# A change to a kernel

A Trainium2 kernel in raw Bass. Each change is traced through the code before it is run; then its result is given, and at the end why.

## The inputs

The reference program's inputs, by name, type and shape:

~~~text
x: float32 [16, 256, 128]
ctx_768: float32 [16, 64, 96]
L0_attn_Wq: float32 [128, 128]
L0_attn_bq: float32 [128]
L0_attn_Wk: float32 [128, 128]
L0_attn_bk: float32 [128]
L0_attn_Wv: float32 [128, 128]
L0_attn_bv: float32 [128]
L0_attn_Wo: float32 [128, 128]
L0_attn_bo: float32 [128]
L0_xattn_Wq: float32 [128, 128]
L0_xattn_bq: float32 [128]
L0_xattn_Wk: float32 [96, 128]
L0_xattn_bk: float32 [128]
L0_xattn_Wv: float32 [96, 128]
L0_xattn_bv: float32 [128]
L0_xattn_W1: float32 [128, 256]
L0_xattn_b1: float32 [256]
L0_xattn_W2: float32 [256, 128]
L0_xattn_b2: float32 [128]
L0_ffn_router_w: float32 [16, 128]
L0_ffn_gate_up_w: float32 [16, 128, 256]
L0_ffn_down_w: float32 [16, 128, 128]
L0_ffn_shared_gate_w: float32 [256, 128]
L0_ffn_shared_up_w: float32 [256, 128]
L0_ffn_shared_down_w: float32 [128, 256]
~~~

## The kernel

This version passes the check below. Parts that the changes do not touch are left out, as marked.

~~~python
import numpy as np
import concourse.bass as bass
from concourse import mybir
from contextlib import ExitStack
F32 = mybir.dt.float32
BF16 = mybir.dt.bfloat16
I32 = mybir.dt.int32
U32 = mybir.dt.uint32
ACT = mybir.ActivationFunctionType
ALU = mybir.AluOpType
AX = mybir.AxisListType
B, S, E = 16, 256, 128
# ... lines 13 to 17 left out
NT = B * S // 128
NE, TOPK, ED, SD = 16, 2, 128, 256
CAP = B * S + 128
TILES = B * S * TOPK // 128 + NE
ROWS = B * S * TOPK
# ... lines 23 to 30 left out
assert sorted(G_ORDER) == GLOBALS
KEY_RUNS = [(f % BLOCK * NB + f // BLOCK, s % BLOCK * NB + s // BLOCK, c, a) for f, s, c, a in RUNS]
assert [k + s * i for k, s, c, _ in KEY_RUNS for i in range(c)] == [g % BLOCK * NB + g // BLOCK for g in G_ORDER]
# ... lines 34 to 59 left out
def shape_constants():
    p, t, k = np.arange(128)[:, None, None], np.arange(NT)[None, :, None], np.arange(TOPK)[None, None, :]
    row_of = ((t * 128 + p) * TOPK + k).reshape(128, NT * TOPK)
# ... lines 63 to 67 left out
def decoder(nc, t, out, phases="ABC"):
    ctx = ExitStack()
    with ctx:
# ... lines 71 to 80 left out
        s_ = Sems("self_")
        c_ = Sems("cross_")
        r_ = Sems("route_")
        e_ = Sems("expert_")
        h_ = Sems("shared_")
        g_ = Sems("gather_")
# ... lines 87 to 126 left out
        part = sb("part", [128, 3, 2 * S], BF16)
# ... lines 128 to 160 left out
        xn3 = [sb(f"xn3_{i}", [128, 2, TOPK, SLOT]) for i in range(3)]
        x3s = sb("x3s", [128, S])
        logits = sb("logits", [128, 2, NE])
        top8 = sb("top8", [128, NT, 8])
        topi = sb("topi", [128, 2, 8], U32)
        topf = sb("topf", [128, 2, TOPK])
        onehot = sb("onehot", [128, NT, TOPK, NE])
        both = sb("both", [128, 2, NE], BF16)
        counts = sb("counts", [128, 3, NE])
        rowpos = sb("rowpos", [128, 2, NE])
        slots = sb("slots", [128, 2 * TOPK])
        picked = sb("picked", [128, 2, TOPK, NE])
        sloti = [sb(f"sloti{i}", [128, 2 * TOPK], I32) for i in range(3)]
# ... lines 174 to 178 left out
        tile_row = sb("tile_row", [1, 2, 128], I32)
        gate = sb("gate", [128, NT * TOPK])
# ... lines 181 to 192 left out
                .rearrange("p (k c) -> p k c", c=E) for i in range(BACK)]
        CV_BANKS = (6, 4, 5, 7)
        PS = [ctx.enter_context(nc.psum_tensor(f"ps{i}", [128, 512], F32)) for i in range(8)]
        A0, A1, MISC = PS[0], PS[1], PS[7]
        P1, P2, OD = PS[2:4], PS[4:6], PS[6]
        ATT_SPREAD = MISC[:, 256:256 + S]
        TT, GU, YT = PS[0:2], PS[2:4], PS[4]
        SHARED_IN, SHARED_OUT = PS[5:7], PS[7]
        ck_scr = nc.dram_tensor("ck_scr", (NP, 2 * D, PAIRS, 2 * B * M), BF16, kind="Internal").ap()
# ... lines 202 to 212 stand in the diff
                    before(i)
# ... lines 214 to 220 stand in the diff
                    turn(i)
            else:
                for i in range(1, STEPS // TURNS):
                    turn(i)
            if most and before:
                before(STEPS // TURNS)
            for s in range(STEPS, STEPS + most):
                step(s, s // TURNS, s % TURNS)
        def due(m):
            return not isinstance(m, int) or 0 <= m < STEPS
# ... lines 231 to 251 left out
        def has(x):
            return not isinstance(x, int) or 0 <= x < B
# ... lines 254 to 256 left out
        CROSS = "B" in phases
# ... lines 258 to 268 left out
        def _(sp):
# ... lines 270 to 288 left out
            for i, name in enumerate(("gate", "up")):
                load(sh_rows[:, 2 * i:2 * i + 2, :], t[f"L0_ffn_shared_{name}_w"].rearrange("(k p) c -> p k c", p=128), "later")
            load(sh_rows[:, 4:6, :], t["L0_ffn_shared_down_w"].rearrange("p (k s) -> p k s", k=2), "later")
            def regroup_self(b, p):
                at_least(sp, s_("pair"), 4 * (b - 1))
                for k in range(3):
                    sp.wait_ge(s_("part"), 3 * b + k + 1)
                    for i in range(NP):
                        if Q_PART[i] == k > 0:
                            sp.dma_start(qs[p][16 * i:16 * i + 16, :, :], part[:, k, 0:S]).then_inc(s_("got"), 16)
                        if K_PART[i] == k:
                            for a in range(2):
                                sp.dma_start(kbd[p][16 * i + 8 * a:16 * i + 8 * a + 8, :, a, :, :].rearrange("r j k n -> r j (k n)"),
                                             part[64 * a:64 * a + 64, k, S:2 * S]).then_inc(s_("got"), 16)
# ... lines 303 to 318 left out
            def regroup_cross(b):
# ... lines 320 to 322 left out
                for k in range(3):
                    sp.wait_ge(c_("part"), 3 * b + k + 1)
                    for i in range(NP):
                        if Q_PART[i] == k:
                            sp.dma_start(cqs[b % 4][16 * i:16 * i + 16, :, :], part[:, k, S * (b % 2):S * (b % 2) + S]).then_inc(c_("got"), 16)
# ... lines 328 to 352 left out
            sp.wait_ge(e_("tile_row"), 1)
            first = []
            def load_first(i):
                first[:] = numbers(sp, tile_row[0:1, 0, bass.ds(RING * i, RING)], NE * CAP + 128 * (NE - 1))
# ... lines 357 to 367 left out
            def rows_back(b):
                got, base = (g_(f"got{b % 4}"), 0) if b % BACK < 4 else (e_(f"in{b % 4}"), 16 * (TILES // 4))
                sp.dma_start(yrow[b % BACK][:, :, :].rearrange("p (u k) c -> p u (k c)", k=TOPK),
                             ys[512 * b:512 * (b + 1), :].rearrange("(u p k) c -> p u (k c)", p=128, k=TOPK)).then_inc(got, 16)
# ... lines 372 to 375 left out
            for b in range(B):
                sp.wait_ge(g_("x_out"), b + 1)
# ... lines 378 to 382 left out
        def _(pool):
# ... lines 384 to 419 left out
            def self_body(b, p):
# ... lines 421 to 426 left out
                elif CROSS and b + 3 < B + 3:
# ... lines 428 to 454 left out
            g.tensor_copy(zero_rows[:, E:E + 2 * NE].bitcast(I32), row_of[:, NT * TOPK:]).then_inc(w_("set"), 1)
# ... lines 456 to 458 left out
            if "B" in phases:
                def send(b, n):
                    if n == 0:
                        wait_apart(pool, (r_("slot"), b + 1), (r_("named"), b + 1), (r_("twin"), b + 1))
                    pool.indirect_dma_start(xs, bass.IndirectOffsetOnAxis(sloti[b % 3][:, n:n + 1], 0),
                                            xn3[b % 3][:, n // TOPK, n % TOPK, :], None).then_inc(r_(f"sent{b % 3}"), 16)
                def route_slots(b, p, between=lambda: None):
# ... lines 466 to 470 left out
                    g.tensor_tensor(picked[:, :, :, :], onehot[:, bass.ds(2 * b, 2), :, :],
                                    rowpos[:, :, :].unsqueeze(2).to_broadcast([128, 2, TOPK, NE]), ALU.mult).then_inc(r_("picked"), 1)
# ... lines 473 to 481 left out
                def cross_body(b):
# ... lines 483 to 493 left out
                    elif b >= B:
# ... lines 495 to 499 left out
                for n in range(1, 2 * TOPK):
                    send(B - 3, n)
                for b in (B - 2, B - 1):
                    for n in range(2 * TOPK):
                        send(b, n)
            if "C" in phases:
                def rows_out(s, i, q):
                    wait_apart(pool, (e_("y"), s + 1))
                    for j in range(1 if s == STEPS - 1 else 2):
# ... lines 509 to 513 left out
        def _(dve):
# ... lines 515 to 519 left out
            def context_part(i):
# ... lines 521 to 524 left out
                elif i in (1, 2):
                    dve.wait_ge(w_("ckpart"), 1)
                    v.tensor_tensor(ckres[:, half], ck32[:, half], ckpart[:, 0, half], ALU.subtract).then_inc(w_("ckres"), 1)
                elif i == 3:
# ... lines 529 to 546 left out
            def cross_rest(b):
                r = slice(S * (b % 2), S * (b % 2) + S)
                dve.wait_ge(c_("part"), 3 * b + 1)
                v.tensor_tensor(res[:, 0:S], qk[b % 2][:, 0:S], part[:, 0, r], ALU.subtract).then_inc(c_("res"), 1)
            def cross_last_part(b):
                r = slice(S * (b % 2), S * (b % 2) + S)
                dve.wait_ge(c_("part"), 3 * b + 2)
                v.tensor_tensor(part[:, 2, r], res[:, 0:S], part[:, 1, r], ALU.subtract).then_inc(c_("part"), 1)
            def cross_spread(b):
                dve.wait_ge(c_("mT_ps"), b + 1)
                q = cqs[b % 4]
                v.tensor_copy(q[SHIFT:128, 0, :], P1[1][:, :].bitcast(BF16)[SHIFT:128, 0:S]).then_inc(c_("mT"), 1)
# ... lines 559 to 578 left out
            def self_rest(b, p):
                dve.wait_ge(s_("part"), 3 * b + 1)
                v.tensor_tensor(res[:, :], qk[p][:, :], part[:, 0, :], ALU.subtract).then_inc(s_("res"), 1)
            def self_last_part(b):
                dve.wait_ge(s_("part"), 3 * b + 2)
                v.tensor_tensor(part[:, 2, :], res[:, :], part[:, 1, :], ALU.subtract).then_inc(s_("part"), 1)
            def row_max(s, b, u, half):
                use = 4 * b + 2 * u + half
                dve.wait_ge(s("scores"), use + 1)
                bank = P1[half]
# ... lines 589 to 595 left out
            def shift_spread(s, b, p):
                dve.wait_ge(s("mT_ps"), b + 1)
                v.tensor_copy(qs[p][SHIFT:128, 0, :], P1[1][:, :].bitcast(BF16)[SHIFT:128, 0:S]).then_inc(s("mT"), 1)
# ... lines 599 to 606 left out
            def self_arrived(b):
                if isinstance(b, int) and b == 0:
                    dve.wait_ge(w_("x_first"), 16)
                elif isinstance(b, int) and b in (1, 3, 9):
# ... lines 611 to 621 left out
            def global_max(b):
                dve.wait_ge(s_("scores_g"), b + 1)
                v.tensor_reduce(nmaxg[:, :, :], P2[1][:, 0:2 * 128].rearrange("p (h k) -> p h k", k=NGLOB),
# ... lines 625 to 643 left out
                                same_head[:, ::D].unsqueeze(2).to_broadcast([128, H, NGLOB]), ALU.mult).then_inc(s_("gtmp"), 1)
            def global_rows(b):
                dve.wait_ge(s_("gtmp"), b + 1)
                dve.wait_ge(s_("attT"), b + 1)
                for first, step, n, to in RUNS:
                    last = v.tensor_reduce(attT[:, first:first + step * (n - 1) + 1:step],
                                           gtmp[:, :, to:to + n].rearrange("p h g -> p g h"), AX.X, ALU.add)
                last.then_inc(s_("att_all"), 1)
            def self_maxima(b, u, half):
# ... lines 653 to 666 stand in the diff
                    global_rows(b - 1)
                if CROSS and b == B:
                    cross_spread(0)
                if has(b + 3):
                    stats(s_, b + 3, self_arrived)
                elif CROSS and b + 3 < B + 3:
                    stats(c_, b + 3 - B, cross_arrived)
                if has(b):
                    global_query_sum(b)
# ... lines 676 to 681 left out
                if b in (6, 7):
                    bias_rows(b - 6)
                if has(b + 3):
                    normalise(s_, b + 3)
                elif CROSS and b + 3 < B + 3:
                    if b + 3 == B:
                        dve.wait_ge(s_("xT_ps"), B)
                    normalise(c_, b + 3 - B)
                if CROSS and b + 1 == B:
# ... lines 691 to 700 stand in the diff
                self_maxima(b + 1, 1, 1)
                if has(b + 1):
# ... lines 703 to 712 stand in the diff
                    dve.wait_ge(c_("nmax"), 4)
                    shift_rows(c_, 0, 0)
                    cross_last_part(1)
            def shift_rows_of_keys(p):
                for a in range(2):
                    v.tensor_copy(kbd[p][SHIFT:128, :, a, :, :].rearrange("r j k n -> r j (k n)"),
                                  held["shift_pair"][SHIFT:128].rearrange("p (j a) -> p j a", a=2)[:, :, a:a + 1].to_broadcast([32, PAIRS, S])).then_inc(w_("laid_out"), 1)
            for p in range(2):
                v.memset(kbd[p][0:KROWS, :, :, :, :], 0.0).then_inc(w_("laid_out"), 1)
# ... lines 722 to 731 left out
            self_last_part(0)
            normalise(s_, 1)
            shift_rows_of_keys(1)
            stats(s_, 2, self_arrived)
            for u in range(2):
                for half in range(2):
                    row_max(s_, 0, u, half)
            normalise(s_, 2)
            global_max(0)
# ... lines 741 to 747 stand in the diff
                    dve.wait_ge(h_("silu"), 2 * u + c + 1)
                    at_least(dve, h_("y_ps"), u)
                    v.tensor_tensor(shs[:, c, :], bank[:, :], sgs[:, c, :], ALU.mult).then_inc(h_("h"), 1)
                def shared_end(u, bank):
                    dve.wait_ge(h_("y_ps"), u + 1)
                    xu = X[:, bass.ds(4 * u, 4), :]
                    v.tensor_tensor(xu, bank[:, :].rearrange("p (t c) -> p t c", t=4), xu, ALU.add).then_inc(h_("x"), 1)
                def cross_reciprocal(b):
                    dve.wait_ge(c_("od"), 2 * b + 2)
# ... lines 757 to 775 left out
                def route_pick(b):
                    wait_apart(dve, (r_("logits"), b + 1))
                    for u in range(2):
                        v.max(top8[:, 2 * b + u, :], logits[:, u, :]).then_inc(r_("top"), 1)
                    for u in range(2):
                        wait_apart(dve, (r_("top"), 2 * b + u + 1))
                        v.max_index(topi[:, u, :], top8[:, 2 * b + u, :], logits[:, u, :]).then_inc(r_("topi"), 1)
                    dve.wait_ge(r_("topi"), 2 * b + 2)
                    v.tensor_copy(topf[:, :, :], topi[:, :, 0:TOPK]).then_inc(r_("topf"), 1)
                def route_marks(b):
                    dve.wait_ge(r_("topf"), b + 1)
                    for u in range(2):
                        v.tensor_tensor(onehot[:, bass.ds(2 * b + u, 1), :, :].squeeze(1), number.unsqueeze(1).to_broadcast([128, TOPK, NE]),
                                        topf[:, u, :].unsqueeze(2).to_broadcast([128, TOPK, NE]), ALU.is_equal).then_inc(r_("onehot"), 1)
                    dve.wait_ge(r_("onehot"), 2 * b + 2)
                    oh = onehot[:, bass.ds(2 * b, 2), :, :]
                    v.tensor_tensor(both[:, :, :], oh[:, :, 0, :], oh[:, :, 1, :], ALU.add).then_inc(r_("both"), 1)
                def cross_body(b):
# ... lines 794 to 805 left out
                    if has(b + 2):
                        cross_rest(b + 2)
# ... lines 808 to 813 left out
                    if has(b + 2):
                        cross_last_part(b + 2)
# ... lines 816 to 828 left out
                def route_slots(b, p):
# ... lines 830 to 836 left out
                    v.tensor_tensor(picked[:, :, :, :], onehot[:, bass.ds(2 * b, 2), :, :],
                                    rowpos[:, :, :].unsqueeze(2).to_broadcast([128, 2, TOPK, NE]), ALU.mult).then_inc(r_("picked"), 1)
# ... lines 839 to 843 left out
                def last_bodies():
# ... lines 845 to 852 left out
                    route_marks(B - 2)
                    route_normalise(B - 1)
                    route_slots(B - 2, (B - 2) % 2)
                    shared_gated(0, 0, P1[1])
                    route_pick(B - 1)
                    route_marks(B - 1)
                    shared_gated(0, 1, P2[1])
                    route_slots(B - 1, (B - 1) % 2)
                for b in range(B):
# ... lines 862 to 872 stand in the diff
                    step[0] += 1
                    ins.then_inc(r_("plan"), 1)
                    dve.wait_ge(r_("plan"), step[0])
                end = used[0]
                dve.wait_ge(r_("rowpos"), 2 * B)
                v.tensor_copy(tails[0:1, :], end[0:1, :]).then_inc(r_("tails"), 1)
                then(v.tensor_tensor(plan[:, COUNT, :], end[:, :], experts[:, NE:2 * NE], ALU.subtract))
                then(v.tensor_scalar(plani[:, 0, :], plan[:, COUNT, :], 127.0, None, ALU.add))
                then(v.tensor_scalar(plani[:, 1, :], plani[:, 0, :], 7, None, ALU.arith_shift_right))
                then(v.tensor_copy(plan[:, TL, :], plani[:, 1, :]))
                then(v.memset(plan[:, ONE, :], 1.0))
                then(v.tensor_tensor_scan(plan[:, CUM, :], plan[:, ONE, :], plan[:, TL, :], 0.0, ALU.mult, ALU.add))
                then(v.tensor_scalar(plan[:, MET, :], plan[:, CUM, :], experts[:, 2 * NE:2 * NE + 1], None, ALU.is_le))
                then(v.tensor_tensor(plan[:, AHEAD, :], plan[:, MET, :], plan[:, TL, :], ALU.mult))
                then(v.tensor_reduce(tile_of[:, 0:1], plan[:, MET, :], AX.X, ALU.add))
                then(v.tensor_reduce(tile_of[:, 1:2], plan[:, AHEAD, :], AX.X, ALU.add))
                then(v.tensor_tensor(tile_of[:, 2:3], experts[:, 2 * NE:2 * NE + 1], tile_of[:, 1:2], ALU.subtract))
                then(v.tensor_scalar(tile_of[:, 2:3], tile_of[:, 2:3], 128.0, None, ALU.mult))
                then(v.scalar_tensor_tensor(tile_of[:, 2:3], tile_of[:, 0:1], float(CAP), tile_of[:, 2:3], ALU.mult, ALU.add))
# ... lines 892 to 905 stand in the diff
                    up = GU[p][:, :].rearrange("p (j h) -> p j h", j=2)[:, :, ED:2 * ED]
                    v.tensor_tensor(eh[p][:, :, :], up, sg[p][:, :, :], ALU.mult).then_inc(e_("h"), 1)
                def evict(m, q, before):
                    dve.wait_ge(e_("y_ps"), m + 1)
                    at_least(dve, e_(f"out{q % 4}"), 32 * before)
                    v.tensor_copy(ey[q % 4][:, :, :], YT[:, 0:2 * E].rearrange("p (j c) -> p j c", j=2)).then_inc(e_("y"), 1)
                def step(s, i, q):
                    if due(s - 1):
                        gated(s - 1, (q + 1) % 2)
# ... lines 915 to 921 stand in the diff
                    if b in ALONE:
                        got, base = (g_(f"got{b % 4}"), 0) if b % BACK < 4 else (e_(f"in{b % 4}"), 16 * (TILES // 4))
                        dve.wait_ge(got, base + 16 * (b // BACK + 1))
                        for k in range(TOPK):
                            if k:
                                dve.wait_ge(g_("first"), b + 2 + ALONE.index(b))
                            for u in range(2):
                                last = v.scalar_tensor_tensor(xb[:, u, :], y[:, u, k, :], gate[:, 4 * b + 2 * u + k:4 * b + 2 * u + k + 1],
                                                              xb[:, u, :], ALU.mult, ALU.add)
                                if not k:
                                    last.then_inc(g_("first"), 1)
                        last.then_inc(g_("x_out"), 1)
                        return
                    dve.wait_ge(g_("scaled"), 2 * TOPK * (b + 1 - sum(a < b for a in ALONE)))
                    v.tensor_tensor(xb, xb, y[:, :, 0, :], ALU.add).then_inc(g_("first"), 1)
                    dve.wait_ge(g_("first"), b + 1 + sum(a < b for a in ALONE))
                    v.tensor_tensor(xb, xb, y[:, :, 1, :], ALU.add).then_inc(g_("x_out"), 1)
                dve.wait_ge(g_("gate_exp"), 1)
# ... lines 940 to 947 stand in the diff
            a_ = nc.scalar
            def context_loads():
                vec = lambda name: t[name].rearrange("(p o) -> p o", o=1)
                for dst, src in ((ctx_rows[:, :, :], t["ctx_768"].rearrange("b m c -> (b m) c").rearrange("(u p) c -> p u c", p=128)),
                                 (cols[:, 3:4], t["L0_xattn_bq"].rearrange("(j r) -> r j", j=PAIRS)),
                                 (cols[:, 4:5], t["L0_xattn_bk"].rearrange("(j r) -> r j", j=PAIRS)),
                                 (cols[:, 2:3], vec("L0_attn_bv")), (cols[:, 5:6], vec("L0_xattn_bv")),
                                 (cols[:, 6:8], t["L0_xattn_b1"].rearrange("(i p) -> p i", p=128)),
# ... lines 956 to 958 left out
            def context_columns():
                act.wait_ge(w_("setup_ps"), 1)
                for i in range(2):
                    a_.copy(ctxT[:, 512 * i:512 * i + 512], PS[2 + i][0:EC, :]).then_inc(w_("ctxT"), 1)
            def context_keys():
                act.wait_ge(w_("zeroed"), 2)
                for i in range(2):
                    act.wait_ge(w_("setup_ps"), 2 + i + 1)
                    for a in range(2):
                        h = slice(64 * a, 64 * a + 64)
                        a_.activation(ck32[h, 8 * i:8 * i + 8, a, :], PS[4 + i][h, :].rearrange("p (b k) -> p b k", k=M), ACT.Identity,
                                      bias=cols[h, 4:5]).then_inc(w_("ck32"), 1)
            def context_values():
                for i in range(4):
                    act.wait_ge(w_("setup_ps"), 4 + i + 1)
                    value_cells(a_, cvbd_all[:, 4 * i:4 * i + 4, :, :], PS[CV_BANKS[i]], w_("cv"))
            def context_rest():
                act.wait_ge(w_("setup_ps"), 9)
                a_.copy(rwT[:, :], PS[6][:, 384:384 + NE]).then_inc(w_("turned"), 1)
                for i in range(2):
                    a_.copy(shT[:, 3 * i:3 * i + 3, :], PS[(6, 4)[i]][:, 0:384].rearrange("p (i c) -> p i c", i=3)).then_inc(w_("turned"), 1)
            def self_columns(b):
# ... lines 981 to 983 left out
                a_.copy(xnT[:, :], A0[:, 0:S]).then_inc(s_("xnT"), 1)
            def self_first_part(b, p):
                act.wait_ge(s_("qk_ps"), 2 * b + 2)
                at_least(act, s_("kgqg"), 2 * b - 2)
                a_.activation(qk[p][:, 0:S], A0[:, 0:S], ACT.Identity, bias=cols[:, 0:1]).then_inc(s_("qk32"), 1)
                a_.activation(qk[p][:, S:2 * S].rearrange("p (k n) -> p n k", n=NB), A0[:, S:2 * S].rearrange("p (n k) -> p n k", n=NB),
# ... lines 990 to 992 left out
                a_.copy(part[:, 0, :], qk[p][:, :]).then_inc(s_("part"), 1)
                act.wait_ge(s_("part"), 3 * b + 1)
                at_least(act, s_("pair"), 4 * (b - 1))
                for i in range(NP):
                    if Q_PART[i] == 0:
                        act.dma_start(qs[p][16 * i:16 * i + 16, :, :], part[:, 0, 0:S]).then_inc(s_("got"), 16)
            def self_second_part(b):
                act.wait_ge(s_("res"), b + 1)
                a_.copy(part[:, 1, :], res[:, :]).then_inc(s_("part"), 1)
            def self_values(b, p, parities=(0, 1)):
                act.wait_ge(s_("values_ps"), b + 1)
                for a in parities:
                    for i in range(2):
                        src = A1[64 * i:64 * i + 64, 0:2 * E].rearrange("p (u g jj a d) -> p u g jj a d", u=2, jj=2, a=2, d=D)[:, :, :, :, a, :]
                        to = vbd[p][64 * a:64 * a + 64, i::2, :, :].rearrange("p u (g jj) c -> p u g (jj c)", jj=2)
                        for jj in range(2):
                            cell = jj * 48 + a * D
                            last = a_.copy(to[:, :, :, cell:cell + D], src[:, :, :, jj, :])
                    last.then_inc(s_("vbd"), 1)
            def self_rows(b, p):
                a_.copy(vtok[p][:, :, :], A1[:, 0:2 * E].rearrange("p (u c) -> p u c", u=2)).then_inc(s_("vtok"), 1)
            def exps(s, b, which):
                for i in which:
                    act.wait_ge(s("pair"), 4 * b + i + 1)
                    if i == 0 and s is s_:
                        at_least(act, s("od"), b)
                    elif s is c_:
# ... lines 1020 to 1022 left out
                    a_.activation(probs[:, 2 * i:2 * i + 2, :], P2[i % 2][:, :].rearrange("p (j q) -> p j q", j=2),
                                  ACT.Exp, scale=SCALE).then_inc(s("probs"), 1)
            def cross_start(b):
                act.wait_ge(c_("xT_ps"), b + 1)
                at_least(act, c_("q_ps"), b)
                a_.copy(xnT[:, :], A0[:, 0:S]).then_inc(c_("xnT"), 1)
            def cross_first_part(b):
                act.wait_ge(c_("q_ps"), b + 1)
                at_least(act, c_("res"), b - 1)
                a_.activation(qk[b % 2][:, 0:S], A0[:, 0:S], ACT.Identity, bias=cols[:, 3:4]).then_inc(c_("qk32"), 1)
# ... lines 1033 to 1035 left out
                at_least(act, c_("part"), 3 * b)
                act.wait_ge(c_("qk32"), b + 1)
                a_.copy(part[:, 0, S * (b % 2):S * (b % 2) + S], qk[b % 2][:, 0:S]).then_inc(c_("part"), 1)
            def cross_second_part(b):
                act.wait_ge(c_("res"), b + 1)
                a_.copy(part[:, 1, S * (b % 2):S * (b % 2) + S], res[:, 0:S]).then_inc(c_("part"), 1)
            def cross_hidden(b):
                act.wait_ge(c_("h_ps"), b + 1)
                at_least(act, c_("y_ps"), b)
                for i in range(2):
                    a_.activation(hT[:, i, :], MISC[:, i * S:(i + 1) * S], ACT.Relu, bias=cb1_[:, i:i + 1]).then_inc(c_("h"), 1)
            def global_query_exp(b):
                act.wait_ge(s_("gq_bias"), 2 * b + 2)
                at_least(act, s_("gq_T"), b)
                a_.activation(pgq[:, :].rearrange("p (n k) -> p k n", n=NB), MISC[:, 0:S].rearrange("p (k n) -> p k n", n=NB), ACT.Exp,
                              bias=gstat[:, 1:2], scale=SCALE, accum_out=gstat[:, 2:3]).then_inc(s_("gq_exp"), 1)
            def global_query_norm(b):
                act.wait_ge(s_("gq_rcp"), b + 1)
                a_.activation(pgq[:, :], pgq[:, :], ACT.Copy, scale=gstat[:, 3:4]).then_inc(s_("gq_norm"), 1)
            def global_exp(b):
                act.wait_ge(s_("gk_ps"), b + 1)
                at_least(act, s_("od"), b)
                a_.activation(probs_g[:, :], P2[0][:, 0:S], ACT.Exp, scale=SCALE).then_inc(s_("gexp"), 1)
            def global_query_turn(b):
                act.wait_ge(s_("gq_T"), b + 1)
                at_least(act, s_("gq_o"), b)
                a_.copy(pgqT[:, :, :], MISC[:, 0:256].rearrange("p (u c) -> p u c", u=2)).then_inc(s_("pgqT"), 1)
            def self_body(b, p):
# ... lines 1064 to 1066 left out
                elif CROSS:
# ... lines 1068 to 1071 left out
                elif CROSS and b + 2 < B + 2:
# ... lines 1073 to 1102 left out
            if "B" in phases:
                def route_turn(b):
                    act.wait_ge(r_("xT_ps"), b + 1)
                    at_least(act, r_("logit_ps"), b)
                    a_.copy(x3s[:, :], A1[:, 0:S]).then_inc(r_("xnT"), 1)
                    a_.copy(x3T[:, bass.ds(S * b, S)], A1[:, 0:S]).then_inc(r_("xnT"), 1)
                def route_twin(b):
                    act.wait_ge(r_("norm"), 2 * b + 2)
                    a_.copy(xn3[b % 3][:, :, 1, 0:E], xn3[b % 3][:, :, 0, 0:E]).then_inc(r_("twin"), 1)
                    a_.copy(xn3[b % 3][:, :, :, E:E + 1].rearrange("p u k o -> p (u k) o").bitcast(I32),
                            row_of[:, bass.ds(4 * b, 4)].unsqueeze(2)).then_inc(r_("named"), 1)
                def route_logits(b):
                    act.wait_ge(r_("logit_ps"), b + 1)
                    at_least(act, r_("topi"), 2 * b)
                    a_.copy(logits[:, :, :], A1[:, 0:2 * NE].rearrange("p (u e) -> p u e", e=NE)).then_inc(r_("logits"), 1)
                def route_counts(b):
                    act.wait_ge(r_("count_ps"), b + 1)
                    at_least(act, r_("rowpos"), 2 * b)
                    a_.copy(counts[:, :, :], A1[:, 0:3 * NE].rearrange("p (i e) -> p i e", e=NE)).then_inc(r_("counts"), 1)
                def shared_silu(u, c, bank):
                    act.wait_ge(h_("gu_ps"), 2 * u + c + 1)
                    at_least(act, h_("h"), 2 * (u - 1) + c + 1)
                    a_.activation(sgs[:, c, :], bank[:, :], ACT.Silu).then_inc(h_("silu"), 1)
                def cross_raw(b):
                    act.wait_ge(c_("od"), 2 * b + 2)
                    at_least(act, c_("attT"), b)
                    a_.copy(att_raw[:, :], OD[:, 0:S]).then_inc(c_("att_raw"), 1)
# ... lines 1130 to 1153 left out
                def last_bodies():
# ... lines 1155 to 1161 left out
                    shared_silu(0, 0, P1[0])
# ... lines 1163 to 1166 left out
                    shared_silu(0, 1, P2[0])
                    route_counts(B - 1)
                act.wait_ge(w_("bo_"), 2)
                for b in range(B):
                    cross_body(b)
                last_bodies()
            if "C" in phases:
                act.wait_ge(r_("tails"), 1)
                def clear_tails(i):
# ... lines 1176 to 1186 stand in the diff
                    at_least(act, e_("y_ps"), s - 4)
                    a, z = 0 if due(s) else 256, 512 if due(s - 3) else 256
                    a_.copy(turned[p][:, a:z], TT[p][:, a:z]).then_inc(e_("turned"), 1)
                def silu(m, p):
                    act.wait_ge(e_("gu_ps"), m + 1)
                    at_least(act, e_("h"), m - 1)
                    gates = GU[p][:, :].rearrange("p (j h) -> p j h", j=2)[:, :, 0:ED]
                    a_.activation(sg[p][:, :, :], gates, ACT.Silu).then_inc(e_("silu"), 1)
                def step(s, i, q):
                    if due(s) or due(s - 3):
# ... lines 1197 to 1208 stand in the diff
                    for i in range(2 * TOPK):
                        y = yrow[b % BACK][:, i:i + 1, :].squeeze(1)
                        a_.activation(y, y, ACT.Copy, scale=gate[:, 4 * b + i:4 * b + i + 1]).then_inc(g_("scaled"), 1)
                act.wait_ge(r_("plan"), PLANNED + 2)
                for b in range(B):
                    if b not in ALONE:
                        scaled(b)
        @block.tensor
        def _(pe):
# ... lines 1218 to 1233 left out
            def context_values():
                for i in range(4):
                    if CV_BANKS[i] == 7:
                        pe.wait_ge(w_("bo_"), 2)
                    elif CV_BANKS[i] < 6:
# ... lines 1239 to 1272 left out
            def self_scores(b, p, u, half):
# ... lines 1274 to 1278 left out
                for j in range(4):
                    for i in range(2):
                        n = 2 * u + i
                        last = mm(P1[half][64 * i:64 * i + 64, j * 128:(j + 1) * 128],
# ... lines 1283 to 1285 left out
            def self_global_scores(b, p):
                pe.wait_ge(s_("kgqg"), 2 * b + 2)
                at_least(pe, s_("probs"), 4 * (b - 1))
                for u in range(2):
                    last = mm(P2[1][:, u * 128:(u + 1) * 128], qk[p][:, u * 128:(u + 1) * 128],
                              kg[p][:, :, :].rearrange("p h g -> p (h g)"), start=True, stop=True)
                last.then_inc(s_("scores_g"), 1)
            def turn_shift(s, b):
                pe.wait_ge(s("mpart"), 2 * b + 2)
                for u in range(2):
                    last = tr(P1[1][:, :].bitcast(BF16)[SHIFT:128, u * 128:(u + 1) * 128],
                              mparts[:, u, :, :].rearrange("p i h -> p (i h)"), identb[:, :])
                last.then_inc(s("mT_ps"), 1)
# ... lines 1299 to 1322 left out
            def cross_scores(b, u, half):
# ... lines 1324 to 1332 left out
                for j in range(4):
                    last = mm(P1[half][:, j * 128:(j + 1) * 128], cqs[b % 4][0:KROWS, 4 * half + j, u * 128:(u + 1) * 128],
# ... lines 1335 to 1339 left out
            def pair(b, p, i):
# ... lines 1341 to 1347 left out
                for jj, j in enumerate(STEP_PAIRS[i]):
                    for n in range(NB):
                        last = mm(P2[i % 2][:, jj * S + n * BLOCK:jj * S + (n + 1) * BLOCK],
# ... lines 1351 to 1356 left out
            def global_keys(b, p):
                pe.wait_ge(s_("probs"), 4 * b + 3)
                mm(P2[0][:, 0:S], kg[p][:, :, :].rearrange("p h g -> p (h g)"), qk[p][:, 0:S], start=True, stop=False)
                mm(P2[0][:, 0:S], shift_glob[SHIFT:128, :], qs[p][SHIFT:128, 0, :], start=False, stop=True).then_inc(s_("gk_ps"), 1)
            def global_query_turn(b):
                pe.wait_ge(s_("gq_norm"), b + 1)
                for u in range(2):
                    last = tr(MISC[:, u * 128:(u + 1) * 128], pgq[:, u * 128:(u + 1) * 128], ident[:, :])
                last.then_inc(s_("gq_T"), 1)
            def global_query_out(b, p):
                pe.wait_ge(s_("pgqT"), b + 1)
                for u in range(2):
                    last = mm(MISC[:, 0:128], vtok[p][:, u, :], pgqT[:, u, :], start=(u == 0), stop=(u == 1))
                last.then_inc(s_("gq_o"), 1)
            def global_values_out(b, p):
# ... lines 1372 to 1383 stand in the diff
                    columns(s_, b + 2, 2)
                elif CROSS and b + 2 < B + 2:
                    if b + 2 == B:
                        pe.wait_ge(s_("qk32"), 2 * B)
                    columns(c_, b + 2 - B, 1)
                if has(b + 1):
                    self_values(b + 1)
                if has(b):
                    for i in range(4):
# ... lines 1393 to 1397 left out
                if has(b - 1):
                    if has(b + 2):
                        pe.wait_ge(s_("xnT"), b + 3)
                    elif CROSS and b + 2 < B + 2:
                        pe.wait_ge(c_("xnT"), b + 3 - B)
                        at_least(pe, s_("x_new"), b - 1)
                    elif CROSS:
                        turn_shift(c_, 0)
# ... lines 1406 to 1412 left out
                elif CROSS and b + 2 < B + 2:
# ... lines 1414 to 1426 left out
                if CROSS and b + 1 == B:
# ... lines 1428 to 1451 left out
            if "B" in phases:
                def shared_in(u, c, banks):
                    at_least(pe, h_("h"), 2 * u + c - (0 if banks is SHARED_IN else 1))
                    for k in range(2):
                        last = mm(banks[k][:, :], shT[:, 2 * k + c, :], x3T[:, bass.ds(512 * u, 512)], start=True, stop=True)
                    last.then_inc(h_("gu_ps"), 1)
                def shared_out(u, bank):
                    pe.wait_ge(h_("h"), 2 * u + 2)
                    at_least(pe, h_("x"), u)
                    for j in range(4):
                        for c in range(2):
                            last = mm(bank[:, j * E:(j + 1) * E], shs[:, c, j * 128:(j + 1) * 128], shT[:, 4 + c, :], start=(c == 0), stop=(c == 1))
                    last.then_inc(h_("y_ps"), 1)
                def cross_pair(b, i):
# ... lines 1466 to 1469 left out
                    for jj, j in enumerate(STEP_PAIRS[i]):
                        last = mm(P2[i % 2][:, jj * S:(jj + 1) * S], ckbd[b % 2][:, j, :, :].rearrange("p a k -> p (a k)"), cqs[b % 4][:, j, :],
# ... lines 1472 to 1531 left out
                def route_count(b):
                    pe.wait_ge(r_("both"), b + 1)
                    pe.wait_ge(r_("logits"), b + 1)
                    mm(A1[:, 0:NE], aheadb[:, 0:128], both[:, 0, :], start=True, stop=True)
                    mm(A1[:, NE:2 * NE], aheadb[:, 0:128], both[:, 1, :], start=True, stop=False)
                    mm(A1[:, NE:2 * NE], aheadb[:, 128:256], both[:, 0, :], start=False, stop=True)
                    mm(A1[:, 2 * NE:3 * NE], aheadb[:, 128:256], both[:, 0, :], start=True, stop=False)
                    mm(A1[:, 2 * NE:3 * NE], aheadb[:, 128:256], both[:, 1, :], start=False, stop=True).then_inc(r_("count_ps"), 1)
                def cross_body(b):
# ... lines 1541 to 1571 left out
                    if has(b + 1):
                        turn_shift(c_, b + 1)
# ... lines 1574 to 1578 left out
                def last_bodies():
# ... lines 1580 to 1584 left out
                    route_logits(B - 2)
                    pe.wait_ge(r_("xnT"), 4)
                    pe.wait_ge(c_("mT"), 3 * B)
                    shared_in(0, 0, P1)
                    route_count(B - 2)
                    pe.wait_ge(c_("probs"), 4 * B)
                    shared_in(0, 1, P2)
                    route_turn(B - 1)
                    route_logits(B - 1)
# ... lines 1594 to 1611 stand in the diff
                pe.wait_ge(e_("tile_of"), 1)
# ... lines 1613 to 1624 stand in the diff
                def load_experts(i):
                    where = i if isinstance(i, int) else 1
                    tiles = range(-8 if where else 0, RING - 2 if where < STEPS // TURNS else 0)
                    held = numbers(pe, tile_row[0:1, 1, bass.ds(RING * i + tiles[0], len(tiles))], NE - 1)
                    expert.clear()
                    expert.update(zip(tiles, held))
                def turns(s, i, q):
                    at_least(pe, e_("turned"), s - 1)
                    if due(s):
                        pe.wait_ge(e_(f"in{q % 4}"), 32 * (2 * i + q // 4 + 1))
                        for j in range(2):
                            last = tr(TT[q % 2][:, 128 * j:128 * j + 128], xt[2 * (s % HELD) + j][:, 0:E], ident[:, :])
                    if due(s - 3):
                        pe.wait_ge(e_("h"), s - 2)
                        for j in range(2):
                            last = tr(TT[q % 2][:, 256 + 128 * j:384 + 128 * j], eh[(q + 1) % 2][:, j, :], ident[:, :])
# ... lines 1641 to 1651 left out
                    for j in range(2):
                        last = mm(YT[:, E * j:E * j + E], turned[p][:, 256 + 128 * j:384 + 128 * j],
                                  wd[:, bass.ds(expert[tile + j], 1), :].squeeze(1), start=True, stop=True)
                    last.then_inc(e_("y_ps"), 1)
                def step(s, i, q):
                    if due(s) or due(s - 3):
                        turns(s, i, q)
                    if due(s - 1):
                        gate_up(s - 1, (q + 1) % 2, 2 * q - 2)
# ... lines 1661 to 1667 stand in the diff
        src = bank[64 * a:64 * a + 64, :].rearrange("p (ng jj a d) -> p ng jj a d", jj=2, a=2, d=D)[:, :, :, a, :]
        full = dst[64 * a:64 * a + 64].rearrange("p n (g jj) c -> p (n g) (jj c)", jj=2)
        for jj in range(2):
            cell = jj * 48 + a * D
            last = eng.copy(full[:, :, cell:cell + D], src[:, :, jj, :])
        last.then_inc(sem, 1)
_INS = ["x", "ctx_768", "L0_attn_Wq", "L0_attn_bq", "L0_attn_Wk", "L0_attn_bk", "L0_attn_Wv", "L0_attn_bv",
        "L0_attn_Wo", "L0_attn_bo", "L0_xattn_Wq", "L0_xattn_bq", "L0_xattn_Wk", "L0_xattn_bk", "L0_xattn_Wv",
        "L0_xattn_bv", "L0_xattn_W1", "L0_xattn_b1", "L0_xattn_W2", "L0_xattn_b2", "L0_ffn_router_w",
# ... lines 1677 to 1691 left out
~~~

## The check

Each version is built for the chip and then run in the instruction-level simulator with its race detector on. The run must end, and the outputs must be finite and agree with the reference within bounds. A version can fail by a data race, a semaphore race, a deadlock, NaN or inf, wrong values, a read of memory that it has not written, or a refusal by the build. The simulator fills memory that was never written with NaN and refuses most reads of bytes that still belong to an earlier tile.

## Change 1, to the kernel above

~~~diff
--- before.py
+++ after.py
@@ -202,11 +202,19 @@
         xs = nc.dram_tensor("expert_in", (NE * CAP + NE * 128, SLOT), F32, kind="Internal").ap()
         ys = nc.dram_tensor("expert_out", (ROWS + 2 * NE * 128, E), F32, kind="Internal").ap()
         ROLLED = ()
-        EARLY = 3
+        EARLY = 2
+        FIRST_PIECE = 4
         TURNS = RING // 2
         ALONE = (3, 8, 13)
         STEPS = TILES // 2
-        assert STEPS // TURNS == B // 2 - EARLY
+        LATE = B // 2 - 1
+        PIECE_STEPS = [FIRST_PIECE + 5 * k // 2 for k in range(3 * (LATE - EARLY))]
+        assert PIECE_STEPS[-1] < STEPS
+        def piece(s):
+            if s not in PIECE_STEPS:
+                return 0, None
+            k = PIECE_STEPS.index(s)
+            return EARLY + k // 3, k % 3
         def step_loop(eng, step, most, before=None, mixed=None):
             def turn(i):
                 if before:
@@ -214,7 +222,7 @@
                 for q in range(TURNS):
                     step(TURNS * i + q, i, q)
                     if mixed:
-                        mixed(i + EARLY, q)
+                        mixed(TURNS * i + q)
             turn(0)
             if eng.engine in ROLLED:
                 with eng.Fori(1, STEPS // TURNS) as i:
@@ -653,14 +661,20 @@
                 if has(b):
                     row_max(s_, b, u, half)
             def self_body(b, p):
+                if has(b + 1):
+                    self_rest(b + 1, 1 - p)
+                elif CROSS and b + 1 == B:
+                    cross_rest(0)
                 if has(b):
                     shift_spread(s_, b, p)
                 if has(b + 1):
                     global_max(b + 1)
                 if has(b - 1):
                     attended(s_, b - 1)
-                if b == 0:
-                    self_last_part(1)
+                if has(b + 1):
+                    self_last_part(b + 1)
+                elif CROSS and b + 1 == B:
+                    cross_last_part(0)
                 if has(b):
                     global_query_max(b)
                 if has(b - 1):
@@ -691,10 +705,6 @@
                     cross_rest(1)
                 self_maxima(b + 1, 0, 0)
                 self_maxima(b + 1, 0, 1)
-                if has(b + 2):
-                    self_rest(b + 2, p)
-                elif CROSS and b + 2 == B:
-                    cross_rest(0)
                 if has(b):
                     global_heads_out(b)
                 self_maxima(b + 1, 1, 0)
@@ -703,10 +713,6 @@
                     self_vg(b + 1, 1 - p)
                     whole_max(b + 1)
                     shift_rows(s_, b + 1, 1 - p)
-                    if has(b + 2):
-                        self_last_part(b + 2)
-                    elif CROSS:
-                        cross_last_part(0)
                 elif CROSS and b + 1 == B:
                     for half in range(4):
                         row_max(c_, 0, half // 2, half % 2)
@@ -741,7 +747,6 @@
             self_vg(0, 0)
             whole_max(0)
             shift_rows(s_, 0, 0)
-            self_rest(1, 1)
             self_loop(dve, self_body)
             if "B" in phases:
                 def shared_gated(u, c, bank):
@@ -862,11 +867,12 @@
                     cross_body(b)
                 last_bodies()
             if "C" in phases:
-                def mixed(u, q):
-                    if q == 2:
-                        shared_end(u - 1, SHARED_OUT)
-                    if q in (5, 7):
-                        shared_gated(u, q // 7, SHARED_IN[1])
+                def mixed(s):
+                    u, part = piece(s - 1)
+                    if part == 2:
+                        shared_end(u, SHARED_OUT)
+                    elif part is not None:
+                        shared_gated(u, part, SHARED_IN[1])
                 COUNT, TL, CUM, MET, AHEAD, ONE = range(6)
                 step = [0]
                 def then(ins):
@@ -892,14 +898,12 @@
                 then(v.tensor_scalar(tile_of[:, 2:3], tile_of[:, 2:3], float(NE * CAP + 128 * (NE - 1)), None, ALU.min))
                 assert step[0] == PLANNED
                 v.tensor_scalar(tile_of[:, 3:4], tile_of[:, 0:1], float(NE - 1), None, ALU.min).then_inc(e_("tile_of"), 1)
+                dve.wait_ge(e_("map_ps"), 1)
+                v.tensor_copy(tile_row[0:1, :, :], TT[0][0:1, 0:256].rearrange("p (i k) -> p i k", i=2)).then_inc(e_("tile_row"), 1)
                 shared_end(0, OD)
                 shared_gated(1, 0, P1[1])
-                dve.wait_ge(e_("map_ps"), 1)
-                v.tensor_copy(tile_row[0:1, :, :], TT[0][0:1, 0:256].rearrange("p (i k) -> p i k", i=2)).then_inc(e_("tile_row"), 1)
                 shared_gated(1, 1, P2[1])
                 shared_end(1, OD)
-                shared_gated(2, 0, P1[1])
-                shared_gated(2, 1, P2[1])
                 def gated(m, p):
                     dve.wait_ge(e_("silu"), m + 1)
                     at_least(dve, e_("tt_ps"), m + 2 if not isinstance(m, int) or m > 1 else 0)
@@ -915,7 +919,8 @@
                     if due(s - 4):
                         evict(s - 4, q, 2 * i + q // 4 - 1)
                 step_loop(dve, step, 4, None, mixed)
-                shared_end(B // 2 - 1, SHARED_OUT)
+                for c in range(2):
+                    shared_gated(LATE, c, SHARED_IN[1])
                 def combine(b):
                     xb = X[:, 2 * b:2 * b + 2, :]
                     y = yrow[b % BACK][:, :, :].rearrange("p (u k) c -> p u k c", k=TOPK)
@@ -940,8 +945,12 @@
                 v.tensor_scalar(gate[:, :], gate[:, :], 1.0, None, ALU.add).then_inc(r_("plan"), 1)
                 dve.wait_ge(r_("plan"), PLANNED + 1)
                 v.reciprocal(gate[:, :], gate[:, :]).then_inc(r_("plan"), 1)
-                dve.wait_ge(h_("x"), B // 2)
+                dve.wait_ge(h_("x"), LATE)
                 for b in range(B):
+                    if b == 2:
+                        shared_end(LATE, SHARED_OUT)
+                    if b == 2 * LATE:
+                        dve.wait_ge(h_("x"), LATE + 1)
                     combine(b)
         @block.scalar
         def _(act):
@@ -1176,11 +1185,11 @@
                     for q, end in enumerate(numbers(act, tails[0:1, bass.ds(4 * i, 4)], NE * CAP - 128)):
                         act.dma_start(xs[bass.ds(end, 128), :], zero_rows[:, bass.ds(4 * i + q, SLOT)]).then_inc(e_("zeros"), 16)
                 clear_tails(NE // 8)
+                clear_tails(NE // 8 + 1)
+                act.wait_ge(r_("both"), B)
+                a_.activation(gate[:, :].rearrange("p (t k) -> p t k", k=TOPK), top8[:, :, 0:TOPK], ACT.Exp, scale=-1.0).then_inc(g_("gate_exp"), 1)
                 shared_silu(1, 0, P1[0])
                 shared_silu(1, 1, P2[0])
-                clear_tails(NE // 8 + 1)
-                shared_silu(2, 0, P1[0])
-                shared_silu(2, 1, P2[0])
                 def copy(s, p):
                     act.wait_ge(e_("tt_ps"), s + 1)
                     at_least(act, e_("gu_ps"), min(s - 1, STEPS) if isinstance(s, int) else s - 1)
@@ -1197,12 +1206,13 @@
                         copy(s, q % 2)
                     if due(s - 1):
                         silu(s - 1, (q + 1) % 2)
-                def mixed(u, q):
-                    if q in (4, 6):
-                        shared_silu(u, q // 6, SHARED_IN[0])
+                def mixed(s):
+                    u, part = piece(s)
+                    if part in (0, 1):
+                        shared_silu(u, part, SHARED_IN[0])
                 step_loop(act, step, 3, None, mixed)
-                act.wait_ge(r_("both"), B)
-                a_.activation(gate[:, :].rearrange("p (t k) -> p t k", k=TOPK), top8[:, :, 0:TOPK], ACT.Exp, scale=-1.0).then_inc(g_("gate_exp"), 1)
+                for c in range(2):
+                    shared_silu(LATE, c, SHARED_IN[0])
                 def scaled(b):
                     got, base = (g_(f"got{b % 4}"), 0) if b % BACK < 4 else (e_(f"in{b % 4}"), 16 * (TILES // 4))
                     act.wait_ge(got, base + 16 * (b // BACK + 1))
@@ -1372,12 +1382,10 @@
                 pe.wait_ge(s_("gmasked"), b + 1)
                 pe.wait_ge(s_("vg"), b + 1)
                 mm(OD[:, 0:S], vg[p][:, :], probs_g[:, :], start=False, stop=True, skip_group_check=True)
-                if has(b + 1):
-                    turn_shift(s_, b + 1)
                 mm(OD[:, S:2 * S], same_head[:, :], probs_g[:, :], start=False, stop=True, skip_group_check=True).then_inc(s_("od"), 1)
             def self_body(b, p):
-                if b == 0:
-                    turn_shift(s_, 0)
+                if has(b):
+                    turn_shift(s_, b)
                 if has(b + 1):
                     self_global_scores(b + 1, 1 - p)
                 if has(b + 2):
@@ -1594,18 +1602,19 @@
                     route_count(B - 1)
                     pe.wait_ge(c_("att_raw"), B)
                     shared_out(0, OD)
-                    shared_in(1, 0, P1)
-                    shared_in(1, 1, P2)
                 pe.wait_ge(w_("set"), 5)
                 for b in range(B):
                     cross_body(b)
                 last_bodies()
             if "C" in phases:
-                def mixed(u, q):
-                    if q == 1 and u > EARLY:
-                        shared_out(u - 1, SHARED_OUT)
-                    if q in (4, 6):
-                        shared_in(u, q // 6, SHARED_IN)
+                def mixed(s):
+                    u, part = piece(s)
+                    if (u, part) == (EARLY, 0):
+                        pe.wait_ge(h_("x"), EARLY)
+                    if part == 2:
+                        shared_out(u, SHARED_OUT)
+                    elif part is not None:
+                        shared_in(u, part, SHARED_IN)
                 pe.wait_ge(r_("xnT"), 2 * B)
                 pe.wait_ge(c_("x_new"), B)
                 pe.wait_ge(r_("counts"), B)
@@ -1613,12 +1622,9 @@
                 for i in range(2):
                     last = tr(TT[0][0:1, i * 128:(i + 1) * 128], tile_of[:, 2 + i:3 + i], ident[:, :])
                 last.then_inc(e_("map_ps"), 1)
+                shared_in(1, 0, P1)
+                shared_in(1, 1, P2)
                 shared_out(1, OD)
-                shared_in(2, 0, P1)
-                shared_in(2, 1, P2)
-                shared_out(2, SHARED_OUT)
-                pe.wait_ge(h_("x"), 2)
-                pe.wait_ge(h_("h"), 6)
                 pe.wait_ge(e_("tile_row"), 1)
                 pe.wait_ge(w_("experts"), 16 * 5)
                 expert = {}
@@ -1661,7 +1667,9 @@
                     if due(s - 4):
                         down(s - 4, (q + 1) % 2, 2 * q - 8)
                 step_loop(pe, step, 4, load_experts, mixed)
-                shared_out(B // 2 - 1, SHARED_OUT)
+                for c in range(2):
+                    shared_in(LATE, c, SHARED_IN)
+                shared_out(LATE, SHARED_OUT)
 W_LOADS, W_LATER = 6, 19
 def value_cells(eng, dst, bank, sem):
     for a in range(2):
~~~

### Trace

**1. Hunks, in order.**
- Constants: `EARLY` 3→2, new `LATE`, `PIECE_STEPS`, `piece(s)`. `mixed` now receives a step number.
- DVE `self_body`: `self_rest`, `self_last_part`, `cross_rest(0)` and `cross_last_part(0)` move to the head of a body. The prologue's `self_rest(1, 1)` goes. Touches `res`, `part`.
- DVE phase C: `mixed` uses `piece(s - 1)`; `tile_row` copy earlier; block 2's preloop work goes; `shared_gated(LATE, c)` after the loop; `h_x` waits and `shared_end(LATE)` moved.
- ACT phase C: `clear_tails` and `gate_exp` earlier; block 2's silu goes; `mixed` by piece; block `LATE` after the loop.
- PE: `turn_shift(s_, b)` moves to the head of body b (P1[1]).
- PE phase C: block 1's `shared_in` moves after the map transposes; two waits go; `mixed` by piece; block `LATE` after the loop (PS[5], PS[6], PS[7]).

**2. Constants.** `TILES` = 16·256·2/128 + 16 = 80, so `STEPS` = 40. The removed assert gave `STEPS // TURNS == B // 2 - EARLY` = 5, which fits `TURNS` = 8. `LATE` = 7. For k = 0..14, `FIRST_PIECE + 5 * k // 2` gives 4, 6, 9, 11, 14, 16, 19, 21, 24, 26, 29, 31, 34, 36, 39. The assertion 39 < 40 holds. `EARLY + k // 3, k % 3` maps steps 4, 6, 9 to block 2 parts 0, 1, 2, and steps 34, 36, 39 to block 6.

**3. `self_rest` and `self_last_part` at the head.** Body 0: `self_rest(1)` waits for `part` ≥ 4, then `self_last_part(1)` for ≥ 5. The old prologue and `b == 0` arm gave this same order. Body 1 handles batch 2, body 14 batch 15, body 15 cross batch 0. Can `res` be overwritten before ACT has copied it? `self_last_part(b)` waits for `3 * b + 2`, which ACT's `a_.copy(part[:, 1, :], res[:, :])` raises, and DVE passes it before the next `self_rest`. Its own earlier read of `res` carries the third `part` increment. The wait `3 * b + 1` of the next `self_rest` counts it, as `part` reaches 3b+4 only with all three of batch b. Closed by that wait.

**4. Could the later `self_rest` deadlock with ACT?** ACT's `self_second_part(b+1)` call is in lines left out. DVE body 0 already met batch 1 in nearly this position in the passing code, but the calls for later batches are unprinted. What is printed gives no cycle: before `self_last_part(b+1)`, DVE needs `mT_ps` (head of PE body b), `scores_g` of b+1 (PE's next printed call) and whatever `attended(b-1)` needs. Left as an unseen point, without a finding.

**5. `turn_shift(s_, b)` at PE's head.** It waits for `mpart` ≥ 2b+2, raised by `shift_rows(s_, b)` at the end of DVE body b−1 (the prologue for b = 0). It writes P1[1] before PE's later work of body b, and `shift_spread(s_, b)` waits for `mT_ps` ≥ b+1. DVE's preceding `self_rest(b + 1, 1 - p)` needs ACT's first part, not this transpose. The removed call sat between two matmuls into OD, a different bank. No circle is visible.

**6. Blocks 1 and 2 around the loop's start.** Does `shared_in(1, 0, P1)` meet the map transposes? They write `TT[0]` = PS[0]; P1 is PS[2:4] and P2 is PS[4:6]. DVE copies `tile_row` after `map_ps`, before `shared_end(0, OD)`; PE's `shared_out(0, OD)` came earlier. The removed `h_h` ≥ 6 protected block 2's banks. Now `shared_out(1, OD)` waits for `h_h` ≥ 4, so P1 and P2 are read out before `GU` and `YT` reuse them. PS[6] is both OD and `SHARED_IN[1]`: the first piece has `pe.wait_ge(h_("x"), EARLY)`, so `shared_end(1, OD)` has read it. Closed.

**7. `gate_exp` earlier.** It reads `top8` after `r_("both")` ≥ B. `both` of batch 15 follows `topf`, `topi` and `top` through DVE's printed waits, so `top8` is complete. DVE touches `gate` only after `g_("gate_exp")`. Closed.

**8. Running `mixed` on PE and ACT.** `step_loop` calls `mixed(TURNS * i + q)` inside `turn(i)`, with i = 0..4 and q = 0..7: s = 0..39. The trailing loop `for s in range(STEPS, STEPS + most): step(...)` calls no `mixed`. PE at s = 4 runs `shared_in(2, 0)`, at 6 `shared_in(2, 1)`, at 9 `shared_out(2)`. A middle trip: s = 19, 21, 24 for block 4. Last: s = 34, 36 for block 6's inputs, and s = 39 for `shared_out(6, SHARED_OUT)`. ACT's parts 0 and 1 end at s = 36. All pieces are covered on both engines.

**9. Running `mixed` on DVE.** It takes `piece(s - 1)` for the same s = 0..39, hence arguments −1..38. Block 2: gated at s = 5 and 7, ended at s = 10. Block 5 is k = 9, 10, 11 (steps 26, 29, 31), ended at s = 32. Block 6's parts 0 and 1 come at s = 35 and 37. Its part 2 is step 39, which needs s = 40. Does any other line run `shared_end(6, SHARED_OUT)`? The four trailing steps skip `mixed`. The printed calls outside it are `shared_end(0, OD)`, `shared_end(1, OD)` and `shared_end(LATE, SHARED_OUT)`, with `LATE` = 7. Nothing ends block 6.

**10. Counting `h_x`.** `shared_end` raises it by 1 through `.then_inc(h_("x"), 1)`. Blocks 0 to 5 give 6. The old code is the cross-check: 0, 1, then u − 1 = 2..6, then 7, giving 8 = `B // 2`.

**11. After the loop.** PE's `shared_out(6)` at s = 39 needs `h_h` ≥ 14 (blocks 0..6, two each, met) and `h_x` ≥ 6, met; it raises `y_ps` to 7. PE then runs `shared_in(7, c)`, ACT the silu, and DVE `shared_gated(7, c)` with `at_least(dve, h_("y_ps"), 7)`, met. PE's `shared_out(7)` next does `at_least(pe, h_("x"), 7)` and stops at 6. DVE, after the gate arithmetic, does `dve.wait_ge(h_("x"), LATE)`, a wait for 7 at a value of 6. The only remaining increments are `shared_end(LATE)`, at b == 2 behind that wait on the same queue. The Trainium skill's page on debugging hangs names an unsatisfiable semaphore wait as a usual cause of a kernel hang. DVE never passes it.

**12. Weighing.** Step 4 leaves calls unseen but shows no fault. The bank reuse in step 6 and the `gate_exp` move are ordered. The missing `shared_end(6)` holds on every schedule, because it follows from the call counts: the assertion guards the last piece against `STEPS`, while DVE trails by one step. It would also leave block 6 out of X, but no output can come from that, since `combine` is never reached. The forecast is a hang, with DVE waiting for `h_x` ≥ 7 and PE for the same value.

Verdict before the run: it deadlocks (chance of passing: 3 in 100).

### Result

The version deadlocked.

~~~text
DeadlockException: Deadlock detected!
simulate(): machine quiescent with 49 timeline(s) still parked — deadlock:
  core 0 I-1376: parked on SemWait { wait: SyncWait { sync_type: semaphore, id: 136, ant_name: Some("gather_x_out"), wait_mode: sem_ge_imm, wait_value: Some(1), wait_reg: None }, receive_overhead_ns: 0 }
  core 0 I-14115: parked on SemWait { wait: SyncWait { sync_type: semaphore, id: 226, ant_name: Some("shared_x"), wait_mode: sem_ge_imm, wait_value: Some(7), wait_reg: None }, receive_overhead_ns: 29 }
  core 0 I-14137: parked on SemWait { wait: SyncWait { sync_type: semaphore, id: 96, ant_name: Some("barrier_Pool_Activation_PE_DVE_SP_gather"), wait_mode: sem_ge_imm, wait_value: Some(4), wait_reg: None }, receive_overhead_ns: 8 }
  core 0 I-5477: parked on SemWait { wait: SyncWait { sync_type: semaphore, id: 226, ant_name: Some("shared_x"), wait_mode: sem_ge_imm, wait_value: Some(7), wait_reg: None }, receive_overhead_ns: 11 }
[cut]
~~~

## Trying a fix

Steps 9 to 11 found this fault: two entries, I-14115 and I-5477, wait for `shared_x` ≥ 7, while only blocks 0 to 5 are ended. `gather_x_out` ≥ 1 follows. The repair ends block `LATE - 1` after DVE's loop, keeping the piece schedule.

~~~diff
--- before.py
+++ after.py
@@ -920,4 +920,5 @@
                         evict(s - 4, q, 2 * i + q // 4 - 1)
                 step_loop(dve, step, 4, None, mixed)
+                shared_end(LATE - 1, SHARED_OUT)
                 for c in range(2):
                     shared_gated(LATE, c, SHARED_IN[1])
~~~

PE raises `y_ps` to 7 at s = 39 without needing this call, so DVE can end block 6 and raise `h_x` to 7. That frees PE's `shared_out(LATE, SHARED_OUT)` and DVE's wait before `combine`; block 7 then gives 8. PS[7] is read before block 7 overwrites it. No new circle appears. The risk left is a fault in the gather phase, which the hang kept from running, or in left-out lines. Chance of passing: 88 in 100.

The patched version passed the check.

The pass confirms that ending block 6 after DVE's loop cures the fault, and it shows no further fault in the simulator; the patched version was not run on a chip. The added call brings its own wait for `h_y_ps` ≥ 7, a count that `shared_gated(LATE, 0, SHARED_IN[1])` already needed. The patch gives up an end of block 6 among DVE's loop steps. `FIRST_PIECE = 3` would keep one there, untried. The assertion `PIECE_STEPS[-1] < STEPS` stays loose: a last piece before step 39 would now be ended twice.

## Why change 1 failed

A wait for at least a count needs enough increments that can be reached without passing that wait. The rule follows from the code; the Trainium skill's page on debugging hangs lists an unsatisfiable wait among the causes of a hang. Before the change, DVE's `mixed` ended block u − 1 at q == 2 for u up to 7, and the tail call ended block 7, so every block had its end. A chip would hang too (not run).

The trace in hindsight. The forecast was right. Step 9 decided it by running the last piece on the lagging engine, and steps 10 and 11 carried the missing increment to the waits; these three steps hold. Steps 4 and 5 leaned on left-out lines, the ACT calls and the body of `shift_rows`. The patched version keeps those moves unchanged, so its pass settles their doubts for the simulator. Step 12's further effect, block 6 missing from X, is the same omission, and the patched version does not have it.

To carry over. When a schedule of pieces is spread over a loop and one engine handles each piece a step later than another, run the last piece on the lagging engine and check that either the loop or a tail call after it supplies its work and its semaphore increment, exactly once.
